# Modulated two-layer block: scan mixer and causal attention with gated feed-forwards

A Trainium2 kernel in raw Bass, and a series of changes to it. Each change is traced through the code, then its result is given.

The kernel sends NB = 8 items through one software pipeline in which every engine runs its own `stage` function. A body of PERIOD = 40 slots handles up to DEPTH = 4 items at once, newest first in each slot, so item b at stage T stands at step 40 * (b - 1) + T of each engine's instruction stream. Attention runs in NG = 4 groups of four heads, with G = NG * b + g: row scores give maxima, the maxima are split into three bf16 parts and loaded into `q_stack`, column scores give `probs`, and `weigh` accumulates into `pv_bank`. Buffers such as `mod`, `v_aug` and the stacks have two copies chosen by the item's parity q. All order between engines comes from named semaphores with cumulative counts.

## The inputs

The reference program's inputs, by name, type and shape:

~~~text
L0_attn_x: float32 [8, 512, 128]
L0_attn_w_norm: float32 [128]
L0_attn_W_in: float32 [128, 96]
L0_attn_b_in: float32 [96]
L0_attn_W_x: float32 [32, 32]
L0_attn_b_x: float32 [32]
L0_attn_W_dt: float32 [32, 32]
L0_attn_b_dt: float32 [32]
L0_attn_W_out: float32 [32, 128]
L0_attn_b_out: float32 [128]
L0_ffn_W_r: float32 [128, 128]
L0_ffn_W_k: float32 [128, 128]
L0_ffn_W_v: float32 [128, 128]
L0_ffn_mu_r: float32 [128]
L0_ffn_mu_k: float32 [128]
L0_c: float32 [8, 128]
L0_wmod: float32 [128, 768]
L1_attn_Wq: float32 [128, 128]
L1_attn_Wk: float32 [128, 128]
L1_attn_Wv: float32 [128, 128]
L1_attn_Wo: float32 [128, 128]
L1_attn_bo: float32 [128]
L1_attn_denom_bias: float32 [1, 16, 1, 1]
L1_ffn_W_r: float32 [128, 128]
L1_ffn_W_k: float32 [128, 128]
L1_ffn_W_v: float32 [128, 128]
L1_ffn_mu_r: float32 [128]
L1_ffn_mu_k: float32 [128]
L1_c: float32 [8, 128]
L1_wmod: float32 [128, 768]
~~~

## The kernel

This version passes the check below. Parts that the changes do not touch are left out, as marked.

~~~python
from contextlib import ExitStack
import concourse.bass as bass
from concourse import mybir
ALU = mybir.AluOpType
ACT = mybir.ActivationFunctionType
AX_X = mybir.AxisListType.X
F32 = mybir.dt.float32
BF16 = mybir.dt.bfloat16
NB = 8
L = 512
D = 128
P = 128
NT = L // P
S = 32
H = 16
HD = D // H
HG = 4
NG = H // HG
NU = 10
HALF = 64
PARTS = 3
Q_SLOT = (0, 1, 2, 0, 1, 0)
K_SLOT = (0, 0, 0, 1, 1, 2)
NS = len(Q_SLOT)
KA = NS * HD
KB = KA + PARTS
NEG = -1.0e30
LOWEST = -3.0e38
LN_EPS = 1e-5
RMS_EPS = 1e-8
LOADS = 2 * 2 * NS
READS = (1, 2, 3, 4, 6, 8, 10, 12, 14, 16)
NR = READS[-1]
PERIOD = NG * NU
DEPTH = 4
T_LOAD = 0
T_LN0 = 4
T_H = 6
T_RMS = 9
T_HN = 12
T_UZG = 14
T_UDT = 16
T_SCAN = 17
T_X1 = 19
T_HAT1 = 22
T_HC0 = 23
T_DIFF0 = 24
T_MIX0 = 26
T_R0 = 27
T_K0 = 29
T_KV0 = 31
T_LN2 = 33
T_HAT2 = 35
T_HC1 = 36
T_Q = 38
T_K = 40
T_V = 46
T_PARTS2 = 42
T_PARTS3 = 44
T_STACK = 46
T_ROW = 60
T_GATE1 = 60
T_GATE2 = 66
T_MAX = T_ROW + NU
T_COL = T_ROW + 2 * NU
T_PV = T_COL + NU + 1
T_TURN = T_PV + 5
T_OC = T_TURN + NU * (NG - 1) + 4
T_X3 = T_OC + 2
T_HAT3 = T_X3 + 3
T_HC2 = T_HAT3 + 1
T_DIFF1 = T_HC2 + 1
T_MIX1 = T_DIFF1 + 2
T_R1 = T_MIX1 + 1
T_K1 = T_R1 + 2
T_KV1 = T_K1 + 2
T_OUT = T_KV1 + 2
assert T_OUT < PERIOD * DEPTH
def build(nc, x, w_in, w_norm, b_in, w_x, b_x, w_dt, b_dt, w_out, b_out, f0, c0T, wmod0,
          wqT, wkT, wvT, woT, bo, denom_bias, f1, c1T, wmod1, out):
    ctx = ExitStack()
    with ctx:
        def sb(name, shape, dt=F32):
            return ctx.enter_context(nc.sbuf_tensor(name, shape, dt))
        def bank(name):
            return ctx.enter_context(nc.psum_tensor(name, [P, 512], F32))
        mod_dram = nc.dram_tensor("mod_rows", (NB, 6 * D), F32).ap()
        q_dram = nc.dram_tensor("q_parts", (2, PARTS, H, HD, L), BF16).ap()
        k_dram = nc.dram_tensor("k_parts", (2, PARTS, H, HD, L), BF16).ap()
        ident = sb("ident", [P, P])
        identb = sb("identb", [P, P], BF16)
        mask_row = sb("mask_row", [P, L], BF16)
        mask_col = sb("mask_col", [P, 2, P], BF16)
        neg_half = sb("neg_half", [P, NT])
        w_in_sb = sb("w_in_sb", [P, 3 * S])
        w_norm_sb = sb("w_norm_sb", [P, 1])
        b_uzg = sb("b_uzg", [3 * S, 1])
        w_xdt = sb("w_xdt", [2 * S, 2 * S])
# ... lines 99 to 194 left out
        hc2_ps hc2_done diff1_done mix1_done r1_ps r1_done k1_ps k1_done ksq1_done kv1_ps kv1_done
        x4_done out_stored waited""".split()
        s = {name: ctx.enter_context(nc.semaphore(name)) for name in names}
        def floor0(count):
            return max(count, 0) if isinstance(count, int) else count
        def stand_alone(eng, count):
            if not isinstance(count, int):
                eng.sem_inc(s["waited"], 1)
        def over(t):
            return t.unsqueeze(1).broadcast_to([t.shape[0], NT, t.shape[1]])
        def along(t):
            return t.unsqueeze(2).broadcast_to([P, NT, D])
        def tiles(t):
            return t.rearrange("p (t c) -> p t c", t=NT)
        def group_at(T, start):
            if 0 <= T - start < PERIOD:
                return (T - start) // NU, (T - start) % NU
            return None, None
        def iterations(eng, stage):
            def body(i, parity):
                for slot in range(PERIOD):
                    for n in range(DEPTH):
                        b = i + 1 - n
                        if not isinstance(b, int) or 0 <= b < NB:
                            stage(b, (parity + 1 - n) % 2, PERIOD * n + slot)
            body(-1, 1)
            body(0, 0)
            body(1, 1)
            with eng.Fori(2, NB - 3, 2) as i:
                body(i, 0)
                body(i + 1, 1)
            for i in range(NB - 2, NB + DEPTH - 2):
                body(i, i % 2)
        block = ctx.enter_context(nc.Block())
        @block.sync
        def _(sp):
            def load(dst, src, name):
                sp.dma_start(dst, src).then_inc(s[name], 16)
            def col(v, lo, hi):
                return v[lo:hi].rearrange("(p o) -> p o", o=1)
            def load_x(b, q):
                load(x_in[:, q], x[bass.ds(b, 1)].rearrange("o (t p) c -> p (o t) c", p=P), "x_loaded")
# ... lines 237 to 261 left out
            sp.wait_ge(s["modrow_done"], 1)
            load(mod_dram.rearrange("b (k c) -> b k c", k=6), mod_row[:, :, :], "mod_stored")
            sp.wait_ge(s["mod_stored"], 16)
            sp.wait_ge(s["pool_const"], 7)
            def stage(b, q, T):
                if T == T_LOAD:
                    if not isinstance(b, int) or b > 0:
                        sp.wait_ge(s["xh_done"], floor0(b - 1))
                        stand_alone(sp, b)
                        sp.wait_ge(s["x_loaded"], 16 * b)
                        stand_alone(sp, b)
                        load_x(b, q)
                        sp.wait_ge(s["mod_loaded"], 16 * b)
                        stand_alone(sp, b)
                    sp.wait_ge(s["wog1_done"], floor0(b - 1))
                    stand_alone(sp, b)
                    sp.wait_ge(s["wg1_done"], floor0(b - 1))
                    stand_alone(sp, b)
                    row = mod_dram[bass.ds(b, 1), :].rearrange("o n -> (o n)").partition_broadcast(P)
                    load(mod[:, q].rearrange("p k c -> p (k c)"), row, "mod_loaded")
                if T == T_STACK:
                    sp.wait_ge(s["part1_done"], 2 * (b + 1))
                    stand_alone(sp, b)
                    sp.wait_ge(s["part2_done"], 2 * (b + 1))
                    stand_alone(sp, b)
                    sp.wait_ge(s["part3_done"], 2 * (b + 1))
                    stand_alone(sp, b)
                    for n, dram in enumerate((q_dram, k_dram)):
                        load(dram[q].rearrange("j h d l -> (h d) j l"), qk_part[:, n], "parts_stored")
                    sp.wait_ge(s["parts_stored"], 32 * (b + 1))
                    stand_alone(sp, b)
                    sp.wait_ge(s["stacks_loaded"], 16 * LOADS * b)
                    stand_alone(sp, b)
                    sp.wait_ge(s["col_ready"], floor0(NU * NG * (b - 1)))
                    stand_alone(sp, b)
                    for stack, dram, slots in ((q_stack, q_dram, Q_SLOT), (k_stack, k_dram, K_SLOT)):
                        for half in range(2):
                            for j, part in enumerate(slots):
                                row = HALF * half + HD * j
                                src = dram[q, part].rearrange("(t s) d l -> s d t l", s=2)[half]
                                load(stack[row:row + HD, q], src, "stacks_loaded")
                g, k = group_at(T, T_MAX)
                if k == 2:
                    G = NG * b + g
                    sp.wait_ge(s["max_loaded"], 16 * HG * G)
                    stand_alone(sp, G)
                    sp.wait_ge(s["max_copied"], G + 1)
                    stand_alone(sp, G)
                    for head in range(HG):
                        t, half = 2 * g + head // 2, head % 2
                        n = PARTS * NT * head
                        load(q_stack[HALF * half + KA:HALF * half + KB, q, t, :],
                             max_rows[n:n + PARTS * NT, g % 2, :], "max_loaded")
                if T == T_OUT:
                    sp.wait_ge(s["x4_done"], b + 1)
                    stand_alone(sp, b)
                    dst = out[bass.ds(b, 1)].rearrange("o (t p) c -> p (o t) c", p=P)
                    load(dst, x4[:, :, :], "out_stored")
# ... lines 320 to 322 left out
        def _(pool):
# ... lines 324 to 336 left out
            nc.gpsimd.memset(neg_half[:, :], -0.5).then_inc(s["pool_const"], 1)
            nc.gpsimd.memset(k_stack[:, 0], -1.0).then_inc(s["pool_const"], 1)
            nc.gpsimd.memset(k_stack[:, 1], -1.0).then_inc(s["pool_const"], 1)
            pool.wait_ge(s["pool_const"], 7)
            def inv_std(n, b):
                pool.wait_ge(s[f"ln{n}_mv"], NT * (b + 1))
                stand_alone(pool, b)
                nc.gpsimd.tensor_scalar(var_eps[n][:, :], mean_var[n][:, :, 1], LN_EPS, None,
                                        ALU.add).then_inc(s[f"ln{n}_rs"], 1)
                pool.wait_ge(s[f"ln{n}_rs"], 2 * b + 1)
                stand_alone(pool, b)
                nc.gpsimd.tensor_tensor(rstd[n][:, :], var_eps[n][:, :], neg_half[:, :],
                                        ALU.pow).then_inc(s[f"ln{n}_rs"], 1)
            def diff(n, b):
                pool.wait_ge(s[f"hc{2 * n}_done"], b + 1)
                stand_alone(pool, b)
                nc.gpsimd.tensor_tensor(h_diff[n], h_ch[2 * n][:, 1:1 + L], h_ch[2 * n][:, 0:L],
                                        ALU.subtract).then_inc(s[f"diff{n}_done"], 1)
            def rest(n, b):
                pool.wait_ge(s["part1_done"], 2 * b + n + 1)
                stand_alone(pool, b)
                nc.gpsimd.tensor_tensor(qk_rest[:, n], qk_full[:, n], qk_part[:, n, 0],
                                        ALU.subtract).then_inc(s["rest_done"], 1)
            def last_part(n, b):
                pool.wait_ge(s["part2_done"], 2 * b + n + 1)
                stand_alone(pool, b)
                nc.gpsimd.tensor_tensor(qk_part[:, n, 2], qk_rest[:, n], qk_part[:, n, 1],
                                        ALU.subtract).then_inc(s["part3_done"], 1)
            def max_parts(G, gp):
                pool.wait_ge(s["row_read"], NR * (G + 1))
                stand_alone(pool, G)
                pool.wait_ge(s["max_ps"], G)
                stand_alone(pool, G)
                full = row_max[:, gp]
                nc.gpsimd.tensor_copy(max_part[:, :, 0, :], full).then_inc(s["max_step"], 1)
                pool.wait_ge(s["max_step"], 3 * G + 1)
                stand_alone(pool, G)
                nc.gpsimd.tensor_tensor(max_rest[:, :, :], full, max_part[:, :, 0, :],
                                        ALU.subtract).then_inc(s["max_step"], 1)
                pool.wait_ge(s["max_step"], 3 * G + 2)
                stand_alone(pool, G)
                nc.gpsimd.tensor_copy(max_part[:, :, 1, :], max_rest[:, :, :]).then_inc(s["max_step"], 1)
                pool.wait_ge(s["max_step"], 3 * G + 3)
                stand_alone(pool, G)
                nc.gpsimd.tensor_tensor(max_part[:, :, 2, :], max_rest[:, :, :], max_part[:, :, 1, :],
                                        ALU.subtract).then_inc(s["max_split"], 1)
            pool.wait_ge(s["vec_const"], 1)
            def stage(b, q, T):
                if T == T_LN0:
                    inv_std(0, b)
                elif T == T_H:
                    pool.wait_ge(s["ln0_hat"], NT * (b + 1))
                    stand_alone(pool, b)
                    pool.wait_ge(s["mod_loaded"], 16 * (b + 1))
                    stand_alone(pool, b)
                    nc.gpsimd.tensor_tensor(x_hat[0][:, :, :], x_hat[0][:, :, :], over(mod[:, q, 1]),
                                            ALU.mult).then_inc(s["h_scaled"], 1)
                    pool.wait_ge(s["h_scaled"], b + 1)
# ... lines 395 to 397 left out
                elif T == T_RMS:
# ... lines 399 to 401 left out
                                            ALU.add).then_inc(s["rms_step"], 1)
                    pool.wait_ge(s["rms_step"], 2 * b + 1)
                    stand_alone(pool, b)
                    nc.gpsimd.tensor_tensor(h_rms[:, :], h_mean[:, :], neg_half[:, :],
                                            ALU.pow).then_inc(s["rms_step"], 1)
                    pool.wait_ge(s["rms_step"], 2 * b + 2)
                    stand_alone(pool, b)
                    nc.gpsimd.tensor_tensor(h_norm[:, :, :], h_tok[:, :, :], along(h_rms[:, :]),
                                            ALU.mult).then_inc(s["hn_done"], 1)
                    nc.gpsimd.tensor_tensor(x_hat[0][:, :, :], h_tok[:, :, :], over(mod[:, q, 2]),
                                            ALU.mult).then_inc(s["gh_done"], 1)
                    pool.wait_ge(s["gh_done"], b + 1)
                    stand_alone(pool, b)
                    nc.gpsimd.tensor_tensor(x_plus_h[:, :, :], x_hat[0][:, :, :], x_in[:, q],
                                            ALU.add).then_inc(s["xh_done"], 1)
                    nc.gpsimd.tensor_tensor(w_out_g[:, :], w_out_sb[:, :], mod[0:S + 1, q, 2],
                                            ALU.mult).then_inc(s["wog_done"], 1)
                    nc.gpsimd.tensor_tensor(wv_g0[:, :], ffn_w[:, 0, 2], mod[:, q, 3],
                                            ALU.mult).then_inc(s["wg0_done"], 1)
# ... lines 421 to 426 left out
                    stand_alone(pool, b)
                    nc.gpsimd.tensor_tensor(x2[:, :, :], x1[:, :, :], ffn_out[0][:, :, :],
                                            ALU.add).then_inc(s["x2_done"], 1)
                elif T == T_LN2:
                    inv_std(2, b)
                elif T == T_Q:
                    rest(0, b)
                elif T == T_K:
                    rest(1, b)
                elif T == T_PARTS3:
                    last_part(0, b)
                    last_part(1, b)
                elif T == T_GATE1:
                    pool.wait_ge(s["x2_done"], b + 1)
                    stand_alone(pool, b)
                    nc.gpsimd.tensor_tensor(g_bo[:, :], bo_sb[:, :], mod[:, q, 4],
                                            ALU.mult).then_inc(s["gbo_done"], 1)
                    pool.wait_ge(s["gbo_done"], b + 1)
                    stand_alone(pool, b)
# ... lines 446 to 454 left out
                elif T == T_DIFF1:
                    diff(1, b)
                elif T == T_KV1:
                    pool.wait_ge(s["kv1_done"], b + 1)
                    stand_alone(pool, b)
                    pool.wait_ge(s["out_stored"], 16 * (b + 1))
                    stand_alone(pool, b)
                    nc.gpsimd.tensor_tensor(x4[:, :, :], x3[:, :, :], ffn_out[1][:, :, :],
                                            ALU.add).then_inc(s["x4_done"], 1)
                g, k = group_at(T, T_MAX)
                if k == 0:
                    max_parts(NG * b + g, g % 2)
            iterations(pool, stage)
        @block.scalar
        def _(act):
            act.wait_ge(s["w_loaded"], 16 * N_WEIGHTS)
            nc.scalar.activation(c_tanh[:, :, :], c_sb[:, :, :], ACT.Tanh, scale=0.5).then_inc(s["c_tanh_done"], 1)
            nc.scalar.activation(exp_bias[:, :], exp_bias[:, :], ACT.Exp).then_inc(s["bias_exp"], 1)
            act.wait_ge(s["vec_const"], 1)
            act.wait_ge(s["mod_ready"], 1)
            def to_channels(n, b, src):
                act.wait_ge(s[f"hc{n}_ps"], b + 1)
                nc.scalar.activation(h_ch[n][:, 1:1 + L], src[:, :], ACT.Identity,
                                     scale=mod_col[:, n, bass.ds(b, 1)],
                                     bias=mod_col[:, n + 3, bass.ds(b, 1)]).then_inc(s[f"hc{n}_done"], 1)
            def ffn_r(n, b, src):
                act.wait_ge(s[f"r{n}_ps"], b + 1)
                nc.scalar.activation(r_tanh[n][:, :], src[:, :], ACT.Tanh, scale=0.5)\
                    .then_inc(s[f"r{n}_done"], 1)
            def ffn_k(n, b, src):
                act.wait_ge(s[f"k{n}_ps"], b + 1)
                nc.scalar.activation(k_sq[n][:, :], src[:, :], ACT.Relu).then_inc(s[f"k{n}_done"], 1)
                act.wait_ge(s[f"k{n}_done"], b + 1)
                nc.scalar.activation(k_sq[n][:, :], k_sq[n][:, :], ACT.Square).then_inc(s[f"ksq{n}_done"], 1)
            def first_part(n, b):
                act.wait_ge(s[("q_full", "k_full")[n]], b + 1)
                nc.scalar.activation(qk_part[:, n, 0], qk_full[:, n], ACT.Copy).then_inc(s["part1_done"], 1)
            def second_part(n, b):
                act.wait_ge(s["rest_done"], 2 * b + n + 1)
                nc.scalar.activation(qk_part[:, n, 1], qk_rest[:, n], ACT.Copy).then_inc(s["part2_done"], 1)
            def stage(b, q, T):
                g, k = group_at(T, T_COL)
                if k is not None:
                    G = NG * b + g
                    if k == 0:
                        act.wait_ge(s["pv_done"], floor0(G - 1))
                    act.wait_ge(s["col_ready"], NU * G + k + 1)
                    nc.scalar.activation(probs[:, g % 2, k], col_bank[k % 2][:, :], ACT.Exp)\
                        .then_inc(s["exp_done"], 1)
                if T == T_RMS:
                    act.wait_ge(s["h_done"], b + 1)
                    nc.scalar.activation(h_sq[:, :, :], h_tok[:, :, :], ACT.Square).then_inc(s["h_sq_done"], 1)
                elif T == T_HN:
                    act.wait_ge(s["hn_ps"], b + 1)
                    nc.scalar.activation(hn_ch[:, :], front[:, :], ACT.Copy).then_inc(s["hn_copied"], 1)
                elif T == T_UZG:
                    act.wait_ge(s["uzg_ps"], b + 1)
                    nc.scalar.activation(uz[:, :], front[0:2 * S, :], ACT.Identity, bias=b_uzg[0:2 * S, :])\
                        .then_inc(s["uz_done"], 1)
                    nc.scalar.activation(g_tanh[:, :], front[2 * S:3 * S, :], ACT.Tanh, scale=0.5,
                                         bias=b_uzg[2 * S:3 * S, :]).then_inc(s["g_done"], 1)
                elif T == T_UDT:
                    act.wait_ge(s["udt_ps"], b + 1)
                    nc.scalar.activation(dt_tanh[:, :], front[S:2 * S, :], ACT.Tanh, scale=0.5,
                                         bias=b_xdt[S:2 * S, :]).then_inc(s["dt_done"], 1)
# ... lines 520 to 529 left out
                elif T == T_Q:
                    act.wait_ge(s["q_ps"], b + 1)
                    nc.scalar.activation(qk_full[:, 0], front[:, :], ACT.Copy, scale=HD ** -0.5)\
                        .then_inc(s["q_full"], 1)
                    first_part(0, b)
                elif T == T_K:
                    act.wait_ge(s["k_ps"], b + 1)
                    nc.scalar.activation(qk_full[:, 1], front[:, :], ACT.Copy).then_inc(s["k_full"], 1)
                    first_part(1, b)
                elif T == T_V:
                    act.wait_ge(s["pv_done"], floor0(NG * (b - 1)))
                    act.wait_ge(s["v_ps"], b + 1)
                    nc.scalar.activation(v_aug[:, q, :, :, 0:HD],
                                         front[:, :].rearrange("p (t h d) -> p t h d", t=NT, h=H),
                                         ACT.Copy).then_inc(s["v_done"], 1)
                elif T == T_PARTS2:
                    second_part(0, b)
                    second_part(1, b)
                elif T == T_OC:
                    act.wait_ge(s["oc_ps"], b + 1)
                    nc.scalar.activation(o_ch[:, :], end[:, :], ACT.Copy).then_inc(s["oc_done"], 1)
                elif T == T_HC2:
                    to_channels(2, b, end)
                elif T == T_R1:
                    ffn_r(1, b, end)
                elif T == T_K1:
                    ffn_k(1, b, end)
                g, k = group_at(T, T_MAX)
                if k == 1:
                    G = NG * b + g
                    act.wait_ge(s["max_loaded"], floor0(16 * HG * (G - 1)))
                    act.wait_ge(s["max_ps"], G + 1)
                    nc.scalar.activation(max_rows[:, g % 2], turn_b[0:HG * PARTS * NT, 0:P],
                                         ACT.Copy).then_inc(s["max_copied"], 1)
                g, k = group_at(T, T_TURN)
                if k == 0:
                    G = NG * b + g
                    act.wait_ge(s["turn_ready"], G)
                    act.wait_ge(s["pv_done"], G + 1)
                    nc.scalar.activation(o_heads[:, :], pv_bank[:, :], ACT.Copy).then_inc(s["o_copied"], 1)
            iterations(act, stage)
        @block.tensor
        def _(pe):
            def turn4(src, dst, done):
                for t in range(NT):
                    mm = pe.transpose(dst[:, P * t:P * (t + 1)], src[:, t], ident[:, :])
                mm.then_inc(s[done], 1)
            def by_tile(dst, lhs, rhs, done):
                for t in range(NT):
                    mm = pe.matmul(dst[:, P * t:P * (t + 1)], lhs[:, P * t:P * (t + 1)], rhs,
                                   start=True, stop=True)
                mm.then_inc(s[done], 1)
            pe.wait_ge(s["c_silu_done"], 1)
            for n in range(2):
                pe.matmul(row_bank[n][0:NB, :], c_silu[:, n], wmod_sb[:, n, 0:4 * D], start=True, stop=True)
                mm = pe.matmul(col_bank[n][0:NB, 0:2 * D], c_silu[:, n], wmod_sb[:, n, 4 * D:6 * D],
                               start=True, stop=True)
            mm.then_inc(s["modrow_ps"], 1)
            for j, (n, k) in enumerate(((0, 4), (1, 1), (1, 4), (0, 3), (1, 0), (1, 3))):
                mm = pe.matmul(front[:, NB * j:NB * (j + 1)], wmod_sb[:, n, D * k:D * (k + 1)], c_silu[:, n],
                               start=True, stop=True)
            mm.then_inc(s["modcol_ps"], 1)
            pe.wait_ge(s["pool_const"], 7)
            pe.wait_ge(s["vec_const"], 1)
            pe.wait_ge(s["mod_ready"], 1)
            def row_unit(b, q, g, k):
                G = NG * b + g
                read = NR * G + READS[k - 2] if k >= 2 else NR * (G - 1) + READS[NU - 2 + k]
                pe.wait_ge(s["row_read"], floor0(read))
                dst = row_bank[k % 2]
                def scores(c0, t, half, tile, start, stop):
                    rows = slice(HALF * half, HALF * half + KA)
                    return pe.matmul(dst[:, c0:c0 + P * (tile + 1)],
                                     q_stack[rows, q, t, P * tile:P * (tile + 1)],
                                     k_stack[rows, q, t, 0:P * (tile + 1)], start=start, stop=stop,
                                     skip_group_check=True)
# ... lines 606 to 610 left out
                else:
                    scores(0, 2 * g, k - 8, 1, True, False)
                    mm = scores(2 * P, 2 * g + 1, k - 8, 1, False, True)
                mm.then_inc(s["row_ready"], 1)
            def col_unit(b, q, g, k):
                G = NG * b + g
                if k == 0:
                    pe.wait_ge(s["max_loaded"], 16 * HG * (G + 1))
                pe.wait_ge(s["exp_done"], floor0(NU * G + k - 1))
                dst = col_bank[k % 2]
                def scores(c0, t, half, tile, start):
                    rows = slice(HALF * half, HALF * half + KB)
                    pe.matmul(dst[:, c0:c0 + L - P * tile], k_stack[rows, q, t, P * tile:P * (tile + 1)],
                              q_stack[rows, q, t, P * tile:L], start=start, stop=False,
                              skip_group_check=True)
                def mask(c0, m, stop):
                    return pe.matmul(dst[:, c0:c0 + P * m], identb[:, :],
                                     mask_col[:, 0:m, :].rearrange("p m c -> p (m c)"),
                                     start=False, stop=stop, skip_group_check=True)
# ... lines 630 to 633 left out
                    scores(0, 2 * g + (k - 4) // 2, k % 2, 3, True)
                    scores(P, 2 * g + (k - 4) // 2, k % 2, 1, False)
                    mm = mask(0, 2, True)
                else:
                    scores(0, 2 * g, k - 8, 2, True)
                    scores(2 * P, 2 * g + 1, k - 8, 2, False)
                    mask(0, 1, False)
                    mm = mask(2 * P, 1, True)
                mm.then_inc(s["col_ready"], 1)
            def weigh(b, q, g, tile):
                G = NG * b + g
                if tile == 0:
                    pe.wait_ge(s["o_copied"], G)
                    pe.wait_ge(s["exp_done"], NU * (G + 1))
                for head in range(HG):
                    if tile == 0:
                        src = probs[:, g % 2, head, :]
                    elif tile == 1:
                        src = probs[:, g % 2, 4 + head, P:]
                    elif tile == 3:
                        src = probs[:, g % 2, 4 + head, 0:P]
                    else:
                        src = probs[:, g % 2, 8 + head % 2, 2 * P * (head // 2):2 * P * (head // 2 + 1)]
                    mm = pe.matmul(pv_bank[32 * head:32 * (head + 1), P * tile:L],
                                   v_aug[:, q, tile, HG * g + head, :],
                                   src, start=(tile == 0), stop=(tile == NT - 1), skip_group_check=True)
                if tile == NT - 1:
                    mm.then_inc(s["pv_done"], 1)
            def ffn_r(n, b, dst):
                pe.wait_ge(s[f"mix{n}_done"], 2 * (b + 1))
                by_tile(dst, mix_r[n], ffn_w[:, n, 0], f"r{n}_ps")
            def ffn_k(n, b, dst):
                pe.wait_ge(s[f"r{n}_done"], b + 1)
                pe.matmul(dst[:, :], ffn_w[:, n, 1], mix_k[n], start=True, stop=True).then_inc(s[f"k{n}_ps"], 1)
            def stage(b, q, T):
                g, k = group_at(T, T_ROW)
                if k is not None:
                    if T == T_ROW:
                        pe.wait_ge(s["stacks_loaded"], 16 * LOADS * (b + 1))
                    row_unit(b, q, g, k)
                g, k = group_at(T, T_COL)
                if k is not None:
                    col_unit(b, q, g, k)
                g, k = group_at(T, T_MAX)
                if k == 1:
                    G = NG * b + g
                    pe.wait_ge(s["o_norm"], floor0(G - 2))
                    pe.wait_ge(s["max_split"], G + 1)
                    stand_alone(pe, G)
                    pe.transpose(turn_b[0:HG * PARTS * NT, 0:P],
                                 max_part[:, :, :, :].rearrange("p h j t -> p (h j t)"),
                                 identb[:, :]).then_inc(s["max_ps"], 1)
                g, k = group_at(T, T_PV)
                if k is not None and k < NT:
                    weigh(b, q, g, k)
                g, k = group_at(T, T_TURN)
                if k == 1:
                    G = NG * b + g
                    pe.wait_ge(s["max_copied"], min(G + 3, NG * NB) if isinstance(G, int) else G + 3)
                    pe.wait_ge(s["o_norm"], G)
                    pe.wait_ge(s["o_copied"], G + 1)
                    turn4(tiles(o_heads[:, :]), turn, "turn_ready")
                if T == T_HN:
                    pe.wait_ge(s["v_done"], b)
                    pe.wait_ge(s["hn_done"], b + 1)
                    turn4(h_norm, front, "hn_ps")
                elif T == T_UZG:
                    pe.wait_ge(s["hn_copied"], b + 1)
                    pe.matmul(front[0:3 * S, :], w_in_sb[:, :], hn_ch[:, :],
                              start=True, stop=True).then_inc(s["uzg_ps"], 1)
                elif T == T_UDT:
                    pe.wait_ge(s["g_done"], b + 1)
                    pe.wait_ge(s["uz_done"], b + 1)
                    stand_alone(pe, b)
                    pe.matmul(front[0:2 * S, :], w_xdt[:, :], uz[:, :],
                              start=True, stop=True).then_inc(s["udt_ps"], 1)
                elif T == T_X1:
                    pe.wait_ge(s["ut_done"], b + 1)
# ... lines 712 to 730 left out
                elif T == T_Q:
                    pe.wait_ge(s["hc1_done"], b + 1)
                    pe.matmul(front[:, :], wq_sb[:, :], h_ch[1][:, 1:],
                              start=True, stop=True).then_inc(s["q_ps"], 1)
                elif T == T_K:
                    pe.wait_ge(s["q_full"], b + 1)
                    pe.matmul(front[:, :], wk_sb[:, :], h_ch[1][:, 1:],
                              start=True, stop=True).then_inc(s["k_ps"], 1)
                elif T == T_V:
                    pe.wait_ge(s["k_full"], b + 1)
                    by_tile(front, h_ch[1][:, 1:], wv_sb[:, :], "v_ps")
                elif T == T_OC:
                    pe.wait_ge(s["o_norm"], NG * (b + 1))
                    turn4(o_tok, end, "oc_ps")
                elif T == T_X3:
# ... lines 746 to 762 left out
        def _(dve):
# ... lines 764 to 766 left out
            for n in range(2):
                nc.vector.memset(v_aug[:, n, :, :, HD + 1:], 0.0).then_inc(s["vec_fill"], 1)
                nc.vector.memset(v_aug[:, n, :, :, HD:HD + 1], 1.0).then_inc(s["vec_fill"], 1)
            dve.wait_ge(s["c_tanh_done"], 1)
            nc.vector.scalar_tensor_tensor(c_silu[:, :, :], c_tanh[:, :, :], 1.0, c_sb[:, :, :], ALU.add,
# ... lines 772 to 790 left out
            dve.wait_ge(s["gate_step"], 9)
            nc.vector.tensor_scalar(gate_size, gate_abs, 0.25, None, ALU.max).then_inc(s["gate_step"], 1)
            dve.wait_ge(s["gate_step"], 10)
            nc.vector.scalar_tensor_tensor(mod_row[:, 2:6], gate_sign, -1.0, gate_size,
                                           ALU.add, ALU.mult).then_inc(s["modrow_done"], 1)
            dve.wait_ge(s["modcol_ps"], 1)
            nc.vector.tensor_scalar(mod_col[:, 0:3], front[:, 0:3 * NB].rearrange("p (k b) -> p k b", k=3),
                                    1.0, None, ALU.add).then_inc(s["gate_step"], 1)
            nc.vector.tensor_copy(mod_col[:, 3:6], front[:, 3 * NB:6 * NB].rearrange("p (k b) -> p k b", k=3))\
                .then_inc(s["mod_ready"], 1)
# ... lines 801 to 817 left out
            def ln_stats(n, b, src):
                for t in range(NT):
                    nc.vector.bn_stats(stats[n][:, t], src[:, t]).then_inc(s[f"ln{n}_stat"], 1)
                dve.wait_ge(s[f"ln{n}_stat"], NT * (b + 1))
                stand_alone(dve, b)
                for t in range(NT):
                    nc.vector.bn_aggr(mean_var[n][:, t], stats[n][:, t]).then_inc(s[f"ln{n}_mv"], 1)
            def normalize(n, b, src):
                dve.wait_ge(s[f"ln{n}_rs"], 2 * (b + 1))
                for t in range(NT):
                    nc.vector.tensor_scalar(x_hat[n][:, t], src[:, t], mean_var[n][:, t, 0:1],
                                            rstd[n][:, t:t + 1], ALU.subtract,
                                            ALU.mult).then_inc(s[f"ln{n}_hat"], 1)
            def mix(n, b):
                dve.wait_ge(s[f"diff{n}_done"], b + 1)
                nc.vector.scalar_tensor_tensor(mix_r[n], h_diff[n], ffn_mu[:, n, 0:1], h_ch[2 * n][:, 0:L],
                                               ALU.mult, ALU.add).then_inc(s[f"mix{n}_done"], 1)
                nc.vector.scalar_tensor_tensor(mix_k[n], h_diff[n], ffn_mu[:, n, 1:2], h_ch[2 * n][:, 0:L],
                                               ALU.mult, ALU.add).then_inc(s[f"mix{n}_done"], 1)
            def ffn_gate(n, b, src):
                dve.wait_ge(s[f"r{n}_done"], b + 1)
                dve.wait_ge(s[f"kv{n}_ps"], b + 1)
                nc.vector.scalar_tensor_tensor(ffn_out[n][:, :, :], tiles(r_tanh[n][:, :]), 1.0,
                                               tiles(src[:, :]), ALU.add, ALU.mult)\
                    .then_inc(s[f"kv{n}_done"], 1)
            def masked_max(dst, src):
                keys = src.shape[1]
                nc.vector.tensor_tensor_reduce(src, src, mask_row[:, L - keys:], 1.0, LOWEST, ALU.add,
                                               ALU.max, dst).then_inc(s["row_read"], 1)
            def stage(b, q, T):
                g, k = group_at(T, T_ROW)
                if k is not None:
                    G = NG * b + g
                    if k == 0:
                        dve.wait_ge(s["max_split"], floor0(G - 1))
                    dve.wait_ge(s["row_ready"], NU * G + k + 1)
                    stand_alone(dve, G)
# ... lines 855 to 864 left out
                if k == 2:
                    G = NG * b + g
# ... lines 867 to 875 left out
                    nc.vector.tensor_tensor(dst, heads[:, :, :, 0:HD],
                                            denom_inv[:, :, :].unsqueeze(3).broadcast_to([P, NT, HG, HD]),
                                            ALU.mult).then_inc(s["o_norm"], 1)
                if T == T_LN0:
                    dve.wait_ge(s["x_loaded"], 16 * (b + 1))
                    ln_stats(0, b, x_in[:, q])
                elif T == T_H:
# ... lines 883 to 911 left out
                    mix(0, b)
                elif T == T_KV0:
                    ffn_gate(0, b, front)
                elif T == T_LN2:
                    dve.wait_ge(s["x2_done"], b + 1)
                    ln_stats(2, b, x2)
                elif T == T_HAT2:
                    normalize(2, b, x2)
                elif T == T_X3:
                    dve.wait_ge(s["x4_done"], b)
                    dve.wait_ge(s["xbo_done"], b + 1)
                    dve.wait_ge(s["wo_ps"], b + 1)
                    nc.vector.tensor_tensor(x3[:, :, :], x_bo[:, q], tiles(end[:, :]), ALU.add)\
                        .then_inc(s["x3_done"], 1)
                    dve.wait_ge(s["x3_done"], b + 1)
                    ln_stats(3, b, x3)
                elif T == T_HAT3:
                    normalize(3, b, x3)
                elif T == T_MIX1:
# ... lines 931 to 934 left out
N_WEIGHTS = 4 + 9 + 4 + 2 + 2 * 5
_INS = ["L0_attn_x", "L0_attn_W_in", "L0_attn_w_norm", "L0_attn_b_in", "L0_attn_W_x", "L0_attn_b_x",
        "L0_attn_W_dt", "L0_attn_b_dt", "L0_attn_W_out", "L0_attn_b_out"]
_FFN = ["W_r", "W_k", "W_v", "mu_r", "mu_k"]
_TURNED = ("W_r", "W_k", "W_v", "Wq", "Wk", "Wv", "Wo", "_c")
def kernel(**inputs):
    import numpy as _np
    import concourse.bacc as _bacc
    from concourse import mybir as _mybir
    from concourse.bass_utils import run_bass_kernel_spmd as _run
    nc = _bacc.Bacc("TRN2", target_bir_lowering=False, num_devices=1)
    arrays = {}
    def give(name):
        a = _np.asarray(inputs[name])
        if name.endswith(_TURNED):
            a = a.T
        a = _np.ascontiguousarray(a)
        arrays[f"in_{name}"] = a
        return nc.dram_tensor(f"in_{name}", a.shape, _mybir.dt.from_np(a.dtype), kind="ExternalInput").ap()
    layer0 = [give(n) for n in _INS]
    f0 = [give(f"L0_ffn_{n}") for n in _FFN]
    c0, wmod0 = give("L0_c"), give("L0_wmod")
    attn = [give(f"L1_attn_{n}") for n in ("Wq", "Wk", "Wv", "Wo", "bo", "denom_bias")]
    f1 = [give(f"L1_ffn_{n}") for n in _FFN]
    c1, wmod1 = give("L1_c"), give("L1_wmod")
    out = nc.dram_tensor("out", (NB, L, D), F32, kind="ExternalOutput").ap()
# ... lines 961 to 964 left out
~~~

## The check

Each version is built for the chip and then run in the instruction-level simulator with its race detector on. The run must end, and the outputs must be finite and agree with the reference within bounds. A version can fail by a data race (a PSUM bank conflict among them), a semaphore race, a deadlock, NaN or inf, wrong values, a read of memory that it has not written, or a refusal by the build. The simulator fills memory that was never written with NaN and refuses most reads of bytes that still belong to an earlier tile.

## Change 1, to the kernel above

~~~diff
--- before.py
+++ after.py
@@ -54,9 +54,8 @@
 T_HC1 = 36
 T_Q = 38
 T_K = 40
-T_V = 46
-T_PARTS2 = 42
-T_PARTS3 = 44
+T_V = 42
+T_PARTS = 44
 T_STACK = 46
 T_ROW = 60
 T_GATE1 = 60
@@ -268,11 +267,7 @@
                     if not isinstance(b, int) or b > 0:
                         sp.wait_ge(s["xh_done"], floor0(b - 1))
                         stand_alone(sp, b)
-                        sp.wait_ge(s["x_loaded"], 16 * b)
-                        stand_alone(sp, b)
                         load_x(b, q)
-                        sp.wait_ge(s["mod_loaded"], 16 * b)
-                        stand_alone(sp, b)
                     sp.wait_ge(s["wog1_done"], floor0(b - 1))
                     stand_alone(sp, b)
                     sp.wait_ge(s["wg1_done"], floor0(b - 1))
@@ -290,8 +285,6 @@
                         load(dram[q].rearrange("j h d l -> (h d) j l"), qk_part[:, n], "parts_stored")
                     sp.wait_ge(s["parts_stored"], 32 * (b + 1))
                     stand_alone(sp, b)
-                    sp.wait_ge(s["stacks_loaded"], 16 * LOADS * b)
-                    stand_alone(sp, b)
                     sp.wait_ge(s["col_ready"], floor0(NU * NG * (b - 1)))
                     stand_alone(sp, b)
                     for stack, dram, slots in ((q_stack, q_dram, Q_SLOT), (k_stack, k_dram, K_SLOT)):
@@ -303,8 +296,6 @@
                 g, k = group_at(T, T_MAX)
                 if k == 2:
                     G = NG * b + g
-                    sp.wait_ge(s["max_loaded"], 16 * HG * G)
-                    stand_alone(sp, G)
                     sp.wait_ge(s["max_copied"], G + 1)
                     stand_alone(sp, G)
                     for head in range(HG):
@@ -433,7 +424,7 @@
                     rest(0, b)
                 elif T == T_K:
                     rest(1, b)
-                elif T == T_PARTS3:
+                elif T == T_PARTS:
                     last_part(0, b)
                     last_part(1, b)
                 elif T == T_GATE1:
@@ -537,12 +528,10 @@
                     nc.scalar.activation(qk_full[:, 1], front[:, :], ACT.Copy).then_inc(s["k_full"], 1)
                     first_part(1, b)
                 elif T == T_V:
-                    act.wait_ge(s["pv_done"], floor0(NG * (b - 1)))
                     act.wait_ge(s["v_ps"], b + 1)
                     nc.scalar.activation(v_aug[:, q, :, :, 0:HD],
                                          front[:, :].rearrange("p (t h d) -> p t h d", t=NT, h=H),
                                          ACT.Copy).then_inc(s["v_done"], 1)
-                elif T == T_PARTS2:
                     second_part(0, b)
                     second_part(1, b)
                 elif T == T_OC:
@@ -690,7 +679,6 @@
                 if k == 1:
                     G = NG * b + g
                     pe.wait_ge(s["max_copied"], min(G + 3, NG * NB) if isinstance(G, int) else G + 3)
-                    pe.wait_ge(s["o_norm"], G)
                     pe.wait_ge(s["o_copied"], G + 1)
                     turn4(tiles(o_heads[:, :]), turn, "turn_ready")
                 if T == T_HN:
@@ -918,7 +906,6 @@
                 elif T == T_HAT2:
                     normalize(2, b, x2)
                 elif T == T_X3:
-                    dve.wait_ge(s["x4_done"], b)
                     dve.wait_ge(s["xbo_done"], b + 1)
                     dve.wait_ge(s["wo_ps"], b + 1)
                     nc.vector.tensor_tensor(x3[:, :, :], x_bo[:, q], tiles(end[:, :]), ALU.add)\
~~~

The change moves T_V to 42, runs `second_part` there, and drops waits on `x_loaded`, `mod_loaded`, `stacks_loaded`, `max_loaded`, `pv_done`, `o_norm` and `x4_done`. Two things are to be checked: whether every count on `x_loaded` and `mod_loaded` can be reached only by the loads its waiter needs, and whether every `weigh` read of `v_aug[:, q]` for item b - 2 precedes its overwrite for item b.

The sync engine issues item 0's load into `mod[:, q]` in `body(-1, 1)` and item 1's in `body(0, 0)`. Between them stand `load_x` for item 1 and waits on `xh_done`, `wog1_done` and `wg1_done`, each at a count of 0. With the `mod_loaded` wait gone, both loads are in flight on one semaphore, which rises as their DMA engines finish. Pool's T_H wait for item 0 asks for 16, and increments of item 1's load can help to fill it. The wait therefore does not prove that `mod[:, 0]` has landed.

As for `x_loaded`, item 2's `load_x` needs `xh_done` at 1, which Pool raises behind this T_H wait.

Item b's `v_aug` matmuls now stand at step 40b + 2. The last group of item b - 2 weighs at steps 40b + 1 to 40b + 4, and the newer item goes first in a slot, so three calls come after the matmuls that raise `v_ps`. That overwrite is unordered too, but begins with item 2. The waits dropped at T_TURN and T_X3 act later than Pool's first T_H.

Verdict: it fails with a semaphore race.

Result: the version failed with a semaphore race.

~~~text
SemaphoreRace: Pool (I-565) waits for semaphore $116 mod_loaded >= 16, which can be met by SP (I-90) (incremented it to 16) and also by SP (I-95) (incremented it to 32): on hardware the wait may pass after either.
~~~

## Change 2, to the kernel above

~~~diff
--- before.py
+++ after.py
@@ -19,18 +19,17 @@
 NU = 10
 HALF = 64
 PARTS = 3
-Q_SLOT = (0, 1, 2, 0, 1, 0)
-K_SLOT = (0, 0, 0, 1, 1, 2)
-NS = len(Q_SLOT)
+NS = PARTS * (PARTS + 1) // 2
 KA = NS * HD
 KB = KA + PARTS
 NEG = -1.0e30
 LOWEST = -3.0e38
 LN_EPS = 1e-5
 RMS_EPS = 1e-8
-LOADS = 2 * 2 * NS
+LOADS = 2 * (PARTS + 1)
 READS = (1, 2, 3, 4, 6, 8, 10, 12, 14, 16)
 NR = READS[-1]
+WEIGH = ((0, 0, 256), (0, 256, 512), (1, 128, 320), (1, 320, 512), (2, 256, 512), (3, 384, 512))
 PERIOD = NG * NU
 DEPTH = 4
 T_LOAD = 0
@@ -38,6 +37,7 @@
 T_H = 6
 T_RMS = 9
 T_HN = 12
+T_XH = 13
 T_UZG = 14
 T_UDT = 16
 T_SCAN = 17
@@ -64,7 +64,7 @@
 T_MAX = T_ROW + NU
 T_COL = T_ROW + 2 * NU
 T_PV = T_COL + NU + 1
-T_TURN = T_PV + 5
+T_TURN = T_PV + len(WEIGH)
 T_OC = T_TURN + NU * (NG - 1) + 4
 T_X3 = T_OC + 2
 T_HAT3 = T_X3 + 3
@@ -85,8 +85,8 @@
         def bank(name):
             return ctx.enter_context(nc.psum_tensor(name, [P, 512], F32))
         mod_dram = nc.dram_tensor("mod_rows", (NB, 6 * D), F32).ap()
-        q_dram = nc.dram_tensor("q_parts", (2, PARTS, H, HD, L), BF16).ap()
-        k_dram = nc.dram_tensor("k_parts", (2, PARTS, H, HD, L), BF16).ap()
+        q_dram = nc.dram_tensor("q_parts", (2, PARTS, HD, H, L), BF16).ap()
+        k_dram = nc.dram_tensor("k_parts", (2, NS, HD, H, L), BF16).ap()
         ident = sb("ident", [P, P])
         identb = sb("identb", [P, P], BF16)
         mask_row = sb("mask_row", [P, L], BF16)
@@ -286,22 +286,30 @@
                     stand_alone(sp, b)
                     sp.wait_ge(s["part3_done"], 2 * (b + 1))
                     stand_alone(sp, b)
-                    for n, dram in enumerate((q_dram, k_dram)):
-                        load(dram[q].rearrange("j h d l -> (h d) j l"), qk_part[:, n], "parts_stored")
-                    sp.wait_ge(s["parts_stored"], 32 * (b + 1))
+                    load(q_dram[q].rearrange("j d h l -> (d h) j l"), qk_part[:, 0], "parts_stored")
+                    slot = 0
+                    for part in range(PARTS):
+                        n = PARTS - part
+                        load(k_dram[q, slot:slot + n].rearrange("j d h l -> (d h) j l"),
+                             qk_part[:, 1, part].unsqueeze(1).broadcast_to([P, n, L]), "parts_stored")
+                        slot += n
+                    sp.wait_ge(s["parts_stored"], 16 * (1 + PARTS) * (b + 1))
                     stand_alone(sp, b)
                     sp.wait_ge(s["stacks_loaded"], 16 * LOADS * b)
                     stand_alone(sp, b)
                     sp.wait_ge(s["col_ready"], floor0(NU * NG * (b - 1)))
                     stand_alone(sp, b)
-                    for stack, dram, slots in ((q_stack, q_dram, Q_SLOT), (k_stack, k_dram, K_SLOT)):
-                        for half in range(2):
-                            for j, part in enumerate(slots):
-                                row = HALF * half + HD * j
-                                src = dram[q, part].rearrange("(t s) d l -> s d t l", s=2)[half]
-                                load(stack[row:row + HD, q], src, "stacks_loaded")
+                    for half in range(2):
+                        load(k_stack[HALF * half:HALF * half + KA, q],
+                             k_dram[q].rearrange("j d (t s) l -> s (j d) t l", s=2)[half], "stacks_loaded")
+                        row = HALF * half
+                        for n in range(PARTS, 0, -1):
+                            load(q_stack[row:row + HD * n, q],
+                                 q_dram[q, 0:n].rearrange("j d (t s) l -> s (j d) t l", s=2)[half],
+                                 "stacks_loaded")
+                            row += HD * n
                 g, k = group_at(T, T_MAX)
-                if k == 2:
+                if k == 3:
                     G = NG * b + g
                     sp.wait_ge(s["max_loaded"], 16 * HG * G)
                     stand_alone(sp, G)
@@ -382,6 +390,9 @@
                                         ALU.subtract).then_inc(s["max_split"], 1)
             pool.wait_ge(s["vec_const"], 1)
             def stage(b, q, T):
+                g, k = group_at(T, T_MAX)
+                if k == 0:
+                    max_parts(NG * b + g, g % 2)
                 if T == T_LN0:
                     inv_std(0, b)
                 elif T == T_H:
@@ -408,6 +419,7 @@
                     stand_alone(pool, b)
                     nc.gpsimd.tensor_tensor(h_norm[:, :, :], h_tok[:, :, :], along(h_rms[:, :]),
                                             ALU.mult).then_inc(s["hn_done"], 1)
+                elif T == T_XH:
                     nc.gpsimd.tensor_tensor(x_hat[0][:, :, :], h_tok[:, :, :], over(mod[:, q, 2]),
                                             ALU.mult).then_inc(s["gh_done"], 1)
                     pool.wait_ge(s["gh_done"], b + 1)
@@ -461,9 +473,6 @@
                     stand_alone(pool, b)
                     nc.gpsimd.tensor_tensor(x4[:, :, :], x3[:, :, :], ffn_out[1][:, :, :],
                                             ALU.add).then_inc(s["x4_done"], 1)
-                g, k = group_at(T, T_MAX)
-                if k == 0:
-                    max_parts(NG * b + g, g % 2)
             iterations(pool, stage)
         @block.scalar
         def _(act):
@@ -555,7 +564,7 @@
                 elif T == T_K1:
                     ffn_k(1, b, end)
                 g, k = group_at(T, T_MAX)
-                if k == 1:
+                if k == 3:
                     G = NG * b + g
                     act.wait_ge(s["max_loaded"], floor0(16 * HG * (G - 1)))
                     act.wait_ge(s["max_ps"], G + 1)
@@ -640,9 +649,10 @@
                     mask(0, 1, False)
                     mm = mask(2 * P, 1, True)
                 mm.then_inc(s["col_ready"], 1)
-            def weigh(b, q, g, tile):
+            def weigh(b, q, g, k):
                 G = NG * b + g
-                if tile == 0:
+                tile, lo, hi = WEIGH[k]
+                if k == 0:
                     pe.wait_ge(s["o_copied"], G)
                     pe.wait_ge(s["exp_done"], NU * (G + 1))
                 for head in range(HG):
@@ -684,7 +694,7 @@
                                  max_part[:, :, :, :].rearrange("p h j t -> p (h j t)"),
                                  identb[:, :]).then_inc(s["max_ps"], 1)
                 g, k = group_at(T, T_PV)
-                if k is not None and k < NT:
+                if k is not None and k < len(WEIGH):
                     weigh(b, q, g, k)
                 g, k = group_at(T, T_TURN)
                 if k == 1:
@@ -946,6 +956,8 @@
     arrays = {}
     def give(name):
         a = _np.asarray(inputs[name])
+        if name.endswith(("Wq", "Wk")):
+            a = a.reshape(H, HD, D).transpose(1, 0, 2).reshape(D, D)
         if name.endswith(_TURNED):
             a = a.T
         a = _np.ascontiguousarray(a)
~~~

The change reorders the part layouts and weights, loads the stacks with fewer DMAs, indexes `weigh` by WEIGH, and moves several stage steps. Two things are to be checked: whether the six `weigh` calls add each tile's product to each column of `pv_bank` exactly once, and whether the rows of `q_stack` and `k_stack` still pair the same parts, heads and channels.

`weigh` takes `tile, lo, hi = WEIGH[k]`, yet its matmul still writes `pv_bank[32 * head:32 * (head + 1), P * tile:L]` from the full `src`; `lo` and `hi` are never used. The six calls carry tiles 0, 0, 1, 1, 2, 3. Both tile 0 calls have `start=(tile == 0)` true, so the second clears and overwrites all 512 columns with the same product, which counts once. Both tile 1 calls have start false and each adds columns 128 to 511. Tile 1 is therefore added twice, while tiles 2 and 3 are added once.

The stack rows hold. `k_dram` slots receive parts 0, 0, 0, 1, 1, 2, and the `q_stack` loads of 3, 2 and 1 parts give 0, 1, 2, 0, 1, 0, the same six pairs. `give` reorders Wq and Wk to (d h), matching `"j d h l -> (d h) j l"`, and `(t s)` still sends head 2t + s to slot t, half s. Eight loads match LOADS.

For every query from 128 on, keys 128 to 255 weigh double in the values and in the ones column of `v_aug`, so the output is wrong.

Verdict: it gives wrong values.

Result: the version gave wrong values.

~~~text
output 0 (8, 512, 128): relative error 9.773e-02 (under 2e-2 is asked for); farthest at (4, 211, 48): 30.694429397583008 for -16.111629486083984
~~~

## Change 3, to the kernel above

~~~diff
--- before.py
+++ after.py
@@ -382,6 +382,9 @@
                                         ALU.subtract).then_inc(s["max_split"], 1)
             pool.wait_ge(s["vec_const"], 1)
             def stage(b, q, T):
+                g, k = group_at(T, T_MAX)
+                if k == 0:
+                    max_parts(NG * b + g, g % 2)
                 if T == T_LN0:
                     inv_std(0, b)
                 elif T == T_H:
~~~

The change adds a call of `max_parts` at the head of the pool `stage`, under the condition `k == 0` on T_MAX. Two things are to be checked: whether `max_step` and `max_split` rise per group by the amounts that their waits assume, and whether `max_part` stays unwritten from the `max_split` count that releases the PE transpose until that transpose has read it.

Pool's `stage` now calls `max_parts` at its head and again at its tail, both under `k == 0`. One call raises `max_step` three times and `max_split` once, and its waits on `max_step` are `3 * G + 1`, `3 * G + 2` and `3 * G + 3`. For group 0 the first call leaves `max_step` at 3. The second call copies into `max_part[:, :, 0, :]`, and the subtract that reads those bytes waits for 1, which is already passed. Nothing orders that read behind the copy. Each Q7 core reads back only its own partitions, and the Trainium skill's GPSIMD page warns only of a different core's, so that page names no harm to the chip at this read; the simulator's rule is broken.

`max_split` rises by two per group. Its count 1 releases PE's transpose of group 0 while the second call, whose waits on `row_read` and on `max_ps` at 0 are already met, rewrites `max_part`. At group 1 PE waits for 2, which group 0 already supplied, so the transpose can take group 0's maxima; that harms a chip. These faults need the transpose one slot later, whereas the unordered subtract is the repeated call's second instruction.

Verdict: it fails with a data race.

Result: the version failed with a data race.

~~~text
RaceCondition: Single-core race (core 0)
READ(max_part) without proper synchronization with prior op WRITE(max_part) which is Pool instruction #61, but this READ is only synchronized with Pool instructions through #59.
Prior Instruction I-722 :  PL TensorCopy wait:S[max_ps]>=0 out=[dt.bfloat16@max_part_set:[[48, 128], [12, 4], [1, 4]]] in=[dt.float32@row_max_set:[[32, 128], [1, 16]]]  update:S[max_step]++1
Current Instruction I-724 :  PL TensorTensor wait:S[max_step]>=1 out=[dt.float32@max_rest_set:[[16, 128], [1, 16]]] in=[dt.float32@row_max_set:[[32, 128], [1, 16]], dt.bfloat16@max_part_set:[[48, 128], [12, 4], [1, 4]]] op=AluOpType.subtract  update:S[max_step]++1
~~~

## Change 4, to the kernel above

~~~diff
--- before.py
+++ after.py
@@ -303,8 +303,6 @@
                 g, k = group_at(T, T_MAX)
                 if k == 2:
                     G = NG * b + g
-                    sp.wait_ge(s["max_loaded"], 16 * HG * G)
-                    stand_alone(sp, G)
                     sp.wait_ge(s["max_copied"], G + 1)
                     stand_alone(sp, G)
                     for head in range(HG):
~~~

The change removes the sync engine's wait on `max_loaded` ahead of the four loads of `max_rows` into `q_stack`. Two things are to be checked: whether `max_copied` at G + 1 implies that the loads of group G - 1 have landed, and whether the wait on `max_loaded` in `col_unit` can be met only by the loads up to its own group.

The loads of group G follow `max_copied` at G + 1. The scalar engine raises that count behind its wait on `max_ps` at G + 1, so PE's transpose of group G has run. That transpose (T_MAX, `k == 1`) stands at step 10G + 31 of PE's stream. `col_unit` of group G - 1 with `k == 0` stands at 10 * (G - 1) + 40 = 10G + 30, one step ahead, and holds PE until `max_loaded` is 16 * 4 * G = 64G. So `max_copied` at G + 1 carries the landing of every load through group G - 1. Group 0 has no predecessor.

The `col_unit` wait of group G asks for 64 * (G + 1) at step 10G + 40. Loads of group G + 1 need `max_copied` at G + 2, hence the transpose at step 10G + 41, which is behind that wait. None of them is in flight while PE waits, so only loads through group G fill the count.

The scalar engine's wait for 64 * (G - 1), before it reuses `max_rows[:, g % 2]`, is already met when the loads of group G - 1 are issued. Only one group's four loads are ever outstanding.

Verdict: it passes the check.

Result: the version passed the check.

## Change 5, to the kernel above

~~~diff
--- before.py
+++ after.py
@@ -54,9 +54,8 @@
 T_HC1 = 36
 T_Q = 38
 T_K = 40
-T_V = 46
-T_PARTS2 = 42
-T_PARTS3 = 44
+T_V = 42
+T_PARTS = 44
 T_STACK = 46
 T_ROW = 60
 T_GATE1 = 60
@@ -433,7 +432,7 @@
                     rest(0, b)
                 elif T == T_K:
                     rest(1, b)
-                elif T == T_PARTS3:
+                elif T == T_PARTS:
                     last_part(0, b)
                     last_part(1, b)
                 elif T == T_GATE1:
@@ -537,12 +536,10 @@
                     nc.scalar.activation(qk_full[:, 1], front[:, :], ACT.Copy).then_inc(s["k_full"], 1)
                     first_part(1, b)
                 elif T == T_V:
-                    act.wait_ge(s["pv_done"], floor0(NG * (b - 1)))
                     act.wait_ge(s["v_ps"], b + 1)
                     nc.scalar.activation(v_aug[:, q, :, :, 0:HD],
                                          front[:, :].rearrange("p (t h d) -> p t h d", t=NT, h=H),
                                          ACT.Copy).then_inc(s["v_done"], 1)
-                elif T == T_PARTS2:
                     second_part(0, b)
                     second_part(1, b)
                 elif T == T_OC:
@@ -690,7 +687,6 @@
                 if k == 1:
                     G = NG * b + g
                     pe.wait_ge(s["max_copied"], min(G + 3, NG * NB) if isinstance(G, int) else G + 3)
-                    pe.wait_ge(s["o_norm"], G)
                     pe.wait_ge(s["o_copied"], G + 1)
                     turn4(tiles(o_heads[:, :]), turn, "turn_ready")
                 if T == T_HN:
@@ -918,7 +914,6 @@
                 elif T == T_HAT2:
                     normalize(2, b, x2)
                 elif T == T_X3:
-                    dve.wait_ge(s["x4_done"], b)
                     dve.wait_ge(s["xbo_done"], b + 1)
                     dve.wait_ge(s["wo_ps"], b + 1)
                     nc.vector.tensor_tensor(x3[:, :, :], x_bo[:, q], tiles(end[:, :]), ALU.add)\
~~~

The change moves T_V to 42, runs `second_part` in that branch, sets T_PARTS to 44, and removes waits on `pv_done`, `o_norm` and `x4_done`. Two things are to be checked: whether every `weigh` read of `v_aug[:, q]` for item b - 2 precedes its overwrite for item b, and whether pool's read of `x3` for each item precedes the next item's write of `x3`.

Item b's v matmuls and its copy into `v_aug[:, q]` now belong to T_V = 42, step 40b + 2. Item b - 2 has the same q, and its group 3 calls `weigh` at T 121 to 124, steps 40b + 1 to 40b + 4. Inside a slot the newer item goes first, so on PE the v matmuls at slot 2 precede the `weigh` calls with k = 1, 2 and 3. The copy now waits only for `v_ps` at b + 1, which says nothing about those three calls. The scalar engine can overwrite `v_aug[:, q]` while PE still has tiles 1 to 3 of item b - 2 to read. This begins with item 2.

`x3` has a second fault. For item b up to 6, the vector engine's `max_split` wait at group 4b + 6 covers Pool's read for item b - 1. Item 7 has no later groups, so its write at T_X3 is unordered against Pool's read for item 6. The dropped `o_norm` wait likewise leaves `turn` uncovered only for groups 30 and 31. Both lie in the closing bodies, long after item 2 overwrites `v_aug`.

Verdict: it fails with a data race.

Result: the version failed with a data race.

~~~text
RaceCondition: Single-core race (core 0)
WRITE(v_aug) without proper synchronization with prior op READ(v_aug) which is PE instruction #397, but this WRITE is only synchronized with PE instructions through #393.
Prior Instruction I-3322 :  PE Matmult out=[dt.float32@pv_bank_set+128:[[512, 32], [1, 384]]] in=[dt.float32@probs_set+7296:[[10240, 128], [1, 384]], dt.float32@v_aug_set+896:[[4096, 128], [1, 32]]] start_tensor_calc=False stop_tensor_calc=False tile_size=(128, 32) tile_position=(0, 0) 
Current Instruction I-1679 : ACT Activation wait:S[v_ps]>=R[Activation_tmp_1648] out=[dt.float32@v_aug_set:[[4096, 128], [32, 64], [1, 8]]] in=[dt.float32@front_set:[[512, 128], [1, 512]], 0, 1, 0] func=ActivationFunctionType.Copy  update:S[v_done]++1
~~~

## Change 6, to the kernel above

~~~diff
--- before.py
+++ after.py
@@ -537,7 +537,6 @@
                     nc.scalar.activation(qk_full[:, 1], front[:, :], ACT.Copy).then_inc(s["k_full"], 1)
                     first_part(1, b)
                 elif T == T_V:
-                    act.wait_ge(s["pv_done"], floor0(NG * (b - 1)))
                     act.wait_ge(s["v_ps"], b + 1)
                     nc.scalar.activation(v_aug[:, q, :, :, 0:HD],
                                          front[:, :].rearrange("p (t h d) -> p t h d", t=NT, h=H),
~~~

The change removes the scalar engine's wait on `pv_done` before it copies `front` into `v_aug[:, q]` at T_V. Two things are to be checked: whether PE issues every `weigh` of item b - 2 before the matmuls of item b that raise `v_ps`, and whether the wait on `v_ps` orders those reads of `v_aug` before the copy for every item, loop iterations included.

Item b copies into `v_aug[:, q]` at T_V = 46, and item b - 2 shares its q. Item b - 2's last group calls `weigh` at T_PV + 30 to T_PV + 33, which is T 121 to 124. In steps these are 40b + 1 to 40b + 4, slots 1 to 4 of body b. PE issues item b's `by_tile(front, h_ch[1][:, 1:], wv_sb[:, :], "v_ps")` at step 40b + 6, slot 6 of the same body. Earlier groups of item b - 2 stand at earlier steps, so every `weigh` precedes the v matmuls in PE's stream.

`v_ps` is raised by the last of those four matmuls, and the scalar engine waits for b + 1. The Trainium skill's TensorE page states that matmuls start and complete in program order, so that count means every `weigh` of item b - 2 has read `v_aug`. PE cannot raise item b + 1's count early, since its v matmuls wait for `k_full` from the scalar engine.

Every body, unrolled or inside `Fori`, emits the same slots in the same order, and the counts use the running b. Items 0 and 1 have no earlier reader. The order holds for all eight items.

Verdict: it passes the check.

Result: the version passed the check.

## Change 7, to the kernel above

~~~diff
--- before.py
+++ after.py
@@ -918,7 +918,6 @@
                 elif T == T_HAT2:
                     normalize(2, b, x2)
                 elif T == T_X3:
-                    dve.wait_ge(s["x4_done"], b)
                     dve.wait_ge(s["xbo_done"], b + 1)
                     dve.wait_ge(s["wo_ps"], b + 1)
                     nc.vector.tensor_tensor(x3[:, :, :], x_bo[:, q], tiles(end[:, :]), ALU.add)\
~~~

The change removes the vector engine's wait on `x4_done` before it writes `x3` at T_X3. Two things are to be checked: whether the remaining waits order pool's read of `x3` into `x4` for item b - 1 before the write of `x3` for item b, and whether that order also holds for the last item, after which no further row groups run.

The vector engine writes `x3` for item b at T_X3 = 132, step 40b + 92. Pool reads `x3` of item b - 1 into `x4` at T_KV1 = 144, step 40b + 64. The remaining `xbo_done` and `wo_ps` waits name item b. Another wait covers most items: at group 4b + 6, step 40b + 80, the vector engine needs `max_split` at 4b + 5. Pool raises that in `max_parts` of group 4b + 4, step 40b + 70, behind its `x4` add. This holds while item b + 1 exists, so for b up to 6.

For item 7 the groups end at 31. Pool's add for item 6 stands at step 344, and its last `max_parts` at step 340. The vector engine's last `max_split` wait asks for 30, and PE's asks for 32 at step 341; both counts are raised ahead of the add. No printed Pool branch serves item 7 between T 100, its last group, and T 132, so no later Pool count reaches the writer through `wo_ps`. The write of `x3` for item 7 is unordered against Pool's read for item 6.

Verdict: it fails with a data race.

Result: the version failed with a data race.

~~~text
RaceCondition: Single-core race (core 0)
WRITE(x3) without proper synchronization with prior op READ(x3) which is Pool instruction #373, but this WRITE is only synchronized with Pool instructions through #372.
Prior Instruction I-1426 :  PL TensorTensor wait:S[out_stored]>=112 out=[dt.float32@x4_set:[[512, 128], [1, 512]]] in=[dt.float32@x3_set:[[512, 128], [1, 512]], dt.float32@ffn_out1_set:[[512, 128], [1, 512]]] op=AluOpType.add  update:S[x4_done]++1
Current Instruction I-7620 : DVE TensorTensor wait:S[wo_ps]>=8 out=[dt.float32@x3_set:[[512, 128], [1, 512]]] in=[dt.float32@x_bo_set+512:[[1024, 128], [1, 512]], dt.float32@end_set:[[512, 128], [1, 512]]] op=AluOpType.add  update:S[x3_done]++1
~~~

## Change 8, to the kernel above

~~~diff
--- before.py
+++ after.py
@@ -28,9 +28,10 @@
 LOWEST = -3.0e38
 LN_EPS = 1e-5
 RMS_EPS = 1e-8
-LOADS = 2 * 2 * NS
+LOADS = 2 * (PARTS + 1)
 READS = (1, 2, 3, 4, 6, 8, 10, 12, 14, 16)
 NR = READS[-1]
+WEIGH = ((0, 0, 256), (0, 256, 512), (1, 128, 320), (1, 320, 512), (2, 256, 512), (3, 384, 512))
 PERIOD = NG * NU
 DEPTH = 4
 T_LOAD = 0
@@ -38,6 +39,7 @@
 T_H = 6
 T_RMS = 9
 T_HN = 12
+T_XH = 13
 T_UZG = 14
 T_UDT = 16
 T_SCAN = 17
~~~

The change sets LOADS to `2 * (PARTS + 1)` and adds the constants WEIGH and T_XH. Two things are to be checked: whether LOADS equals the number of DMAs per item on `stacks_loaded`, so that PE's wait before `row_unit` covers all of `q_stack` and `k_stack`, and whether the added constants leave `weigh` and the pool schedule consistent with the rest of the kernel.

T_STACK issues loads for two stacks, two halves and the six entries of `Q_SLOT` or `K_SLOT`: 24 DMAs per item, each adding 16 to `stacks_loaded`, or 384. LOADS is now 2 * (3 + 1) = 8. At T_ROW for item 0 PE waits for `16 * LOADS * (b + 1)` = 128. All 24 loads are issued with no wait among them, so any mix of their increments can reach 128. The first 12 are the `q_stack` loads, so even eight complete loads in issue order would leave four of `q_stack` and all twelve of `k_stack` outstanding. `row_unit` then reads both stacks while loads are still writing them. The wait does not identify which loads have landed.

The sync engine's own wait before reloading, `16 * LOADS * b`, is too small in the same way. It first asks for a nonzero count at item 1's T_STACK, step 46, after PE's wait for item 0 at step 20.

WEIGH and T_XH are named nowhere else: `weigh` still takes a tile with `k < NT`, and no Pool branch tests T_XH. They alter nothing. The race lies at PE's `stacks_loaded` wait.

Verdict: it fails with a semaphore race.

Result: the version failed with a semaphore race.

~~~text
SemaphoreRace: PE (I-2771) waits for semaphore $181 stacks_loaded >= 128, which can be met by SP (I-106) (incremented it to 16), SP (I-107) (incremented it to 32), SP (I-108) (incremented it to 48), SP (I-109) (incremented it to 64), SP (I-110) (incremented it to 80), SP (I-111) (incremented it to 96), SP (I-112) (incremented it to 112), SP (I-113) (incremented it to 128) and also by SP (I-122) (incremented it to 272), SP (I-123) (incremented it to 288), SP (I-124) (incremented it to 304), SP (I-125) (incremented it to 320), SP (I-126) (incremented it to 336), SP (I-127) (incremented it to 352), SP (I-128) (incremented it to 368), SP (I-129) (incremented it to 384): on hardware the wait may pass after either.
~~~

## Change 9, to the kernel above

~~~diff
--- before.py
+++ after.py
@@ -690,7 +690,6 @@
                 if k == 1:
                     G = NG * b + g
                     pe.wait_ge(s["max_copied"], min(G + 3, NG * NB) if isinstance(G, int) else G + 3)
-                    pe.wait_ge(s["o_norm"], G)
                     pe.wait_ge(s["o_copied"], G + 1)
                     turn4(tiles(o_heads[:, :]), turn, "turn_ready")
                 if T == T_HN:
~~~

The change removes PE's wait on `o_norm` before `turn4` writes `turn` at T_TURN. Two things are to be checked: whether the `o_norm` wait at an earlier `max_part` transpose in PE's order covers the vector engine's read of `turn` for group G - 1, and whether that read is also ordered before the write for the final groups, when no later transposes are issued.

PE's `turn4` for group G stands at T_TURN with `k == 1`, step 10G + 57, and must follow the vector engine's read of `turn` for group G - 1, that is `o_norm` at G. The `max_part` transpose of group G' stands at step 10G' + 31 and waits for `o_norm` at G' - 2. The transpose of group G + 2, at step 10G + 51, precedes `turn4` and asks for exactly G. While that group exists, so for G up to 29, the order holds.

Groups end at 31. Before `turn4` of group 30, step 357, the last transpose is group 31's, which asks for `o_norm` at 29; 30 is needed. `max_copied` is capped at 32 and reaches back only to that transpose. `o_copied` at 31 rests on `turn_ready` at 30 and `pv_done` at 31, both PE's own counts. T_OC for item 6 asks for 28, and for item 7 comes at step 370.

So PE can write `turn` while the vector engine reads group 29 from that bank. The Trainium skill's PSUM page says the hardware raises a collision error there and does not arbitrate.

Verdict: it fails with a data race.

Result: the version failed with a data race.

~~~text
PsumBankConflict: PSUM bank conflict (core 0): PE WRITE(turn) and the earlier DVE READ(turn) both use PSUM bank 7, partitions 0-31, and nothing orders them: the earlier instruction is DVE instruction #1614 and engine PE is only synchronized with DVE instructions through #1610. Two engines may not access one 2048-byte PSUM bank within the same 32-partition quadrant at the same time, reads included and whether or not their bytes overlap (here partitions 0-127 on DVE and 0-127 on PE): the bank is one single-ported RAM per partition and the hardware does not arbitrate. On trn2 the NEFF runs to completion and NRT reports TRAINIUM_NC_ERROR_TYPE_PSUM_COLLISION (NRT_EXEC_COMPLETED_WITH_ERR, code 1004), a colliding read can return corrupted data and a colliding Activation or DVE write is mostly dropped; measured for every pairing of a PE write, an Activation read or write and a DVE read or write in one block, clean across quadrants and across banks. Order the two with a semaphore wait, or put them on different banks. (neuron-cc's scheduler fences such pairs, in a pass concourse does not run; Tile serializes the accesses to each PSUM bank.)
[cut]
~~~

## Change 10, to the kernel above

~~~diff
--- before.py
+++ after.py
@@ -542,7 +542,6 @@
                     nc.scalar.activation(v_aug[:, q, :, :, 0:HD],
                                          front[:, :].rearrange("p (t h d) -> p t h d", t=NT, h=H),
                                          ACT.Copy).then_inc(s["v_done"], 1)
-                elif T == T_PARTS2:
                     second_part(0, b)
                     second_part(1, b)
                 elif T == T_OC:
~~~

The change removes the T_PARTS2 branch line, so the two `second_part` calls run at T_V, after the `v_aug` copy. Two things are to be checked: whether the scalar engine can reach `second_part` at 46 without work that pool issues after its `part2_done` wait at T_PARTS3, and whether `qk_rest` and `qk_part` keep each item's values until all their readers have finished.

Pool stops at T_PARTS3 = 44, slot 4 of body b, until `part2_done` rises; the scalar engine now supplies it in slot 6, at T_V. Ahead of it the scalar engine needs `v_ps`, `pv_done` and `rest_done`. `rest_done` comes from Pool's T_Q and T_K, the latter in slot 0. `pv_done` and `v_ps` come from PE: `weigh` of item b - 2 ends in slot 4, and the v matmuls wait for `k_full` from slot 0. The exps of slots 4 and 5 need column units, whose last `max_loaded` wait is in slot 0; Pool's `max_parts` fall in slots 0, 10, 20 and 30. Pool's slot 4 work for item b + 1, `inv_std(0, b)`, precedes its stop. No circle closes.

`rest(n, b)` rewrites `qk_rest` behind the previous item's `last_part`, which waited for that item's `part2_done`, so the scalar engine's reads are finished. The stores of `qk_part` end before `stacks_loaded` releases PE at T_ROW, slot 20. Item b + 1's q matmul is in slot 38, and the scalar engine waits for `q_ps` before any new part. Each reader keeps its item's values.

Verdict: it passes the check.

Result: the version passed the check.
